# A change to a kernel

A Trainium2 kernel in raw Bass. Each change is traced through the code before it is run; then its result is given, and at the end why.

## The inputs

The reference program's inputs, by name, type and shape:

~~~text
L0_attn_x: float32 [8, 512, 256]
L0_attn_Wq: float32 [256, 256]
L0_attn_Wk: float32 [256, 256]
L0_attn_Wv: float32 [256, 256]
L0_ffn_gate_w: float32 [16, 256]
L0_ffn_w1: float32 [16, 256, 1024]
L0_ffn_w2: float32 [16, 1024, 256]
L1_attn_in_proj_w: float32 [1024, 256]
L1_attn_conv1d_w: float32 [512, 4]
L1_attn_conv1d_b: float32 [512]
L1_attn_x_proj_w: float32 [48, 512]
L1_attn_dt_proj_w: float32 [512, 16]
L1_attn_dt_proj_b: float32 [512]
L1_attn_A_log: float32 [512, 16]
L1_attn_D_param: float32 [512]
L1_attn_out_proj_w: float32 [256, 512]
L1_ffn_weight: float32 [256, 256]
L1_ffn_bias: float32 [256]
~~~

## The kernel

This version passes the check below. Parts that the changes do not touch are left out, as marked.

~~~python
from contextlib import ExitStack
import concourse.bass as bass
from concourse import mybir
F32 = mybir.dt.float32
BF16 = mybir.dt.bfloat16
I32 = mybir.dt.int32
U32 = mybir.dt.uint32
ALU = mybir.AluOpType
ACT = mybir.ActivationFunctionType
AX = mybir.AxisListType
P = 128
BATCH, SEQ, DM = 8, 512, 256
TT = SEQ // P
NT = BATCH * TT
KD = DM // P
HEADS, HD = 16, 16
GH = 4
GROUPS = HEADS // GH
VW = 32
EXPERTS, HID = 16, 1024
HC = HID // P
CAP = int(1.25 * BATCH * SEQ / EXPERTS)
SLOTS = EXPERTS * CAP
SLOT_TILES = [(0, P), (P, P), (2 * P, CAP - 2 * P)]
DI = 512
DC = DI // P
NS = 16
DTR = 16
TAPS = 4
NG = 4
EPS = 1e-5
SCALE = HD ** -0.5
QB = 32
NBLK = DM // QB
GRID_MAX = 7.5
K_PARTS = [0, 1, 2, 0, 1, 0]
Q_PARTS = [0, 0, 0, 1, 1, 2]
STACK = HD * len(K_PARTS)
MROWS = 3
def route_block(nc, io, sb):
    with ExitStack() as ctx:
        def buf(name, shape, dt=F32):
            return ctx.enter_context(nc.sbuf_tensor(name, shape, dt))
        def sem(name):
            return ctx.enter_context(nc.semaphore(name))
# ... lines 46 to 68 left out
        xt_ps = ctx.enter_context(nc.psum_tensor("xt_ps1", [P, KD, SEQ], F32))
        lg_ps = ctx.enter_context(nc.psum_tensor("lg_ps", [P, TT, EXPERTS], F32))
        cum_ps = ctx.enter_context(nc.psum_tensor("cum_ps", [P, NT, EXPERTS], F32))
        tot_ps = ctx.enter_context(nc.psum_tensor("tot_ps", [P, NT, EXPERTS], F32))
# ... lines 73 to 91 left out
        with nc.Block() as block:
            @block.sync
            def _(sp):
# ... lines 95 to 103 left out
                for r in range(0, SLOTS, rows):
                    sp.dma_start(io["dispatch"][r:r + rows, :].rearrange("(p r) d -> p (r d)", p=P),
                                 zeros[:, :]).then_inc(zero_filled, 16)
                sp.dma_start(io["expert_out"][SLOTS:SLOTS + P, :], zeros[:, 0:DM]).then_inc(zero_filled, 16)
                sp.wait_ge(zero_filled, 16 * (SLOTS // rows + 1))
            @block.vector
            def _(dve):
                nc.vector.memset(ones[:, :], 1.0)
                nc.vector.memset(zero_nt[:, :], 0.0)
                nc.vector.memset(power[:, :], -0.5).then_inc(pow_set, 1)
                dve.wait_ge(x_loaded, 16 * BATCH)
                with dve.Fori(0, BATCH) as b:
                    dve.drain()
# ... lines 117 to 126 left out
                with dve.Fori(0, BATCH) as b:
# ... lines 128 to 133 left out
                    n.then_inc(xn_ready, 1)
                dve.wait_ge(logits_copied, BATCH)
                nc.vector.tensor_reduce(top[:, :], logits[:, :, :], AX.X, ALU.max)
                dve.drain()
# ... lines 138 to 179 left out
            def _(pool):
# ... lines 181 to 185 left out
                pool.wait_ge(slots_ready, 1)
                pool.wait_ge(xn_kept, BATCH + 1)
                pool.wait_ge(zero_filled, 16 * (SLOTS // (zeros.shape[1] // DM * P) + 1))
                for t in range(NT):
# ... lines 190 to 194 left out
            def _(act):
                act.sem_inc(xt_copied, 1)
                act.sem_inc(xn_kept, 1)
                with act.Fori(0, BATCH) as b:
                    act.wait_ge(xn_ready, b + 1)
                    nc.scalar.activation(sb["xn"][:, bass.ds(b * TT, TT), :], xn_cur[:, :, :], ACT.Copy).then_inc(xn_kept, 1)
# ... lines 201 to 208 left out
            def _(pe):
                pe.wait_ge(const_loaded, 64)
                with pe.Fori(0, BATCH) as b:
                    pe.wait_ge(xn_ready, b + 1)
                    for k in range(KD):
# ... lines 214 to 229 left out
def attend_block(nc, io, sb):
    with ExitStack() as ctx:
        def buf(name, shape, dt=F32):
            return ctx.enter_context(nc.sbuf_tensor(name, shape, dt))
        def sem(name):
            return ctx.enter_context(nc.semaphore(name))
# ... lines 236 to 241 left out
        rope_c = buf("rope_c", [P, 2, SEQ])
        parts = buf("parts", [P, 3, 4, SEQ], BF16)
        q_st = buf("q_st", [P, HEADS, SEQ], BF16)
        k_st = buf("k_st", [P, HEADS, SEQ], BF16)
        v = buf("v", [P, TT, HEADS, VW])
        m = buf("m", [P, 2, TT, GH])
        nil = buf("nil", [P, TT, GH])
# ... lines 249 to 256 left out
        w1 = buf("w1", [P, 2, KD, HID])
        w2 = buf("w2", [P, 2, HC, DM])
        rows = buf("rows", [P, 2, len(SLOT_TILES), DM])
        rows_t = buf("rows_t", [P, KD, CAP])
        hid = buf("hid", [P, HC, CAP])
        e_out = buf("e_out", [P, 2, len(SLOT_TILES), DM])
        rope_s = e_out[:, :, :, :].rearrange("p i j d -> p (i j d)")[:, 0:2 * SEQ].rearrange("p (u t) -> p u t", t=SEQ)
        ps = ctx.enter_context(nc.psum_tensor("ps2", [P, 8, SEQ], F32))
        const_loaded = sem("const_loaded2")
        set_up = sem("set_up2")
        xn_copied = sem("xn_copied2")
        xt_done = sem("xt_done2")
        xt_copied = sem("xt_copied2")
        qk_done = sem("qk_done")
        rope_done = sem("rope_done")
        parts_ready = sem("parts_ready")
        parts_stored = sem("parts_stored")
        stacked = sem("stacked")
        v_done = sem("v_done")
        v_copied = sem("v_copied")
        s_done = sem("s_done")
        s_reduced = sem("s_reduced")
        m_split = sem("m_split")
        m_turned = sem("m_turned")
        m_row_ready = sem("m_row_ready")
        m_stored = sem("m_stored")
        m_placed = sem("m_placed")
        st_done = sem("st_done")
        prob_ready = sem("prob_ready")
        pv_done = sem("pv_done")
        o_copied = sem("o_copied")
# ... lines 288 to 295 left out
        hid_done = sem("hid_done")
        hid_ready = sem("hid_ready")
        e_done = sem("e_done")
        e_copied = sem("e_copied")
        e_stored = sem("e_stored")
        ST = [0, 2]
        S0 = 4
        PV = 6
        TURN = 7
        V0 = 2
        ROWS = [0, 0]
        HIDE = [2, 2]
        E_OUT = [(4, 5), (6, 3)]
        STEPS = 2 * TT
        ALL = GROUPS * STEPS
        LOOK = 15
        PB = 5
        PVS = ALL // 2
        PROJECT_AT = [21, 22, 24, 25]
        NEXT = 18
        TURN_AT = [(g + 1) * STEPS - LOOK + 2 for g in range(1, GROUPS)]
        TILES = len(SLOT_TILES)
        with nc.Block() as block:
            @block.sync
            def _(sp):
                sp.dma_start(attn_w[:, :, :], io["attn_w"].rearrange("(k p) c -> p k c", p=P)).then_inc(const_loaded, 16)
                sp.dma_start(cos[:, :], io["cos"]).then_inc(const_loaded, 16)
                sp.dma_start(sin[:, :], io["sin"]).then_inc(const_loaded, 16)
                sp.sem_inc(x1_stored, 16)
                def load_expert(i, e):
                    sp.dma_start(w1[:, i, :, :], io["w1"][e].rearrange("(k p) h -> p k h", p=P)).then_inc(w_loaded[i], 16)
                    sp.dma_start(w2[:, i, :, :], io["w2"][e].rearrange("(k p) d -> p k d", p=P)).then_inc(w_loaded[i], 16)
                    for j, (s0, n) in enumerate(SLOT_TILES):
                        sp.dma_start(rows[0:n, i, j, :], io["dispatch"][bass.ds(e * CAP + s0, n), :]).then_inc(w_loaded[i], 16)
                def sequence(b, more):
                    sp.wait_ge(parts_ready, b * 2 + 2)
                    for part in range(3):
                        sp.dma_start(io["parts"][part].rearrange("u p t -> p u t"), parts[:, part, :, :]).then_inc(parts_stored, 16)
                    sp.wait_ge(v_done, b * 2 + 2)
                    sp.wait_ge(parts_stored, b * 48 + 48)
                    for st, u0, order in ((q_st, 0, Q_PARTS), (k_st, 2, K_PARTS)):
                        for j, part in enumerate(order):
                            sp.dma_start(st[j * HD:(j + 1) * HD, :, :],
                                         io["parts"][part, u0:u0 + 2].rearrange("u (h d) t -> d (u h) t", d=HD)).then_inc(stacked, 16)
                    sp.wait_ge(x1_ready, b + 1)
                    sp.wait_ge(x1_stored, b * 16 + 16)
                    sp.dma_start(x_res[:, :, :], io["x"][b].rearrange("(t p) c -> p t c", p=P)).then_inc(x_loaded, 16)
                    for i in range(2):
                        for j, (s0, n) in enumerate(SLOT_TILES):
                            sp.wait_ge(e_copied, (2 * b + i) * TILES + j + 1)
                            sp.dma_start(io["expert_out"][bass.ds((2 * b + i) * CAP + s0, n), :], e_out[0:n, i, j, :]).then_inc(e_stored, 16)
                        sp.wait_ge(e_stored, (2 * b + i + 1) * TILES * 16)
                        if more:
                            load_expert(i, 2 * b + 2 + i)
                        if i == 0:
                            place_maxima(b, 0)
                    for g in range(1, GROUPS):
                        place_maxima(b, g)
                    sp.wait_ge(x1_ready, b + 2)
                    sp.dma_start(io["x1"][b], att[:, :, :]).then_inc(x1_stored, 16)
                def place_maxima(b, g):
                    sp.wait_ge(m_row_ready, b * GROUPS + g + 1)
                    sp.dma_start(io["maxima"], m_row[:, :]).then_inc(m_stored, 16)
                    sp.wait_ge(m_stored, (b * GROUPS + g + 1) * 16)
                    sp.dma_start(q_st[STACK:STACK + MROWS, g * GH:(g + 1) * GH, :],
                                 io["maxima"].rearrange("(r h) t -> r h t", h=GH)).then_inc(m_placed, 16)
                for i in range(2):
                    load_expert(i, i)
                with sp.Fori(0, BATCH - 1) as b:
                    sequence(b, True)
                sequence(BATCH - 1, False)
                sp.wait_ge(x1_stored, BATCH * 16 + 16)
                sp.wait_ge(e_stored, EXPERTS * TILES * 16)
            @block.gpsimd
            def _(pool):
                nc.gpsimd.memset(v[:, :, :, HD:VW], 0.0)
                pool.drain()
                nc.gpsimd.memset(v[:, :, :, HD:HD + 1], 1.0)
                pool.drain()
                nc.gpsimd.memset(k_st[STACK:P, :, :], -1.0)
                pool.drain()
                nc.gpsimd.memset(nil[:, :, :], 0.0)
# ... lines 378 to 380 left out
                nc.gpsimd.memset(sb["pick"][:, :, :], 0.0)
                for part in range(3):
                    pool.drain()
                    nc.gpsimd.affine_select(out=sb["pick"][:, :, :], in_=sb["pick"][:, :, :], compare_op=ALU.not_equal, fill=1.0,
                                            base=-part * 2 * NS, pattern=[[-1, 2 * NS], [0, P]], channel_multiplier=1)
                pool.drain()
                pool.sem_inc(x1_ready, 1)
                with pool.Fori(0, BATCH) as b:
                    for g in range(GROUPS):
                        pool.wait_ge(s_reduced, 2 * (b * ALL + (g + 1) * STEPS))
                        pool.wait_ge(m_turned, b * GROUPS + g + 1)
                        top = m[:, g % 2, :, :]
# ... lines 393 to 407 left out
            def _(act):
                def copy_turned(b):
                    for k in range(KD):
                        act.wait_ge(xt_done, b * KD + k + 1)
                        nc.scalar.activation(xn_t[:, k, :], ps[:, S0 + k, :], ACT.Copy).then_inc(xt_copied, 1)
                copy_turned(0)
                with act.Fori(0, BATCH) as b:
                    for i in range(2):
                        act.wait_ge(v_done, b * 2 + i + 1)
                        nc.scalar.activation(v[:, 2 * i:2 * i + 2, :, 0:HD],
                                             ps[:, V0 + i, :].rearrange("p (t h d) -> p t h d", t=2, d=HD), ACT.Copy).then_inc(v_copied, 1)
                    for i in range(2):
                        for k in range(KD):
                            act.wait_ge(rows_turned, (2 * b + i) * KD + k + 1)
                            nc.scalar.activation(rows_t[:, k, :], ps[:, ROWS[i] + k, 0:CAP], ACT.Copy).then_inc(rows_copied, 1)
                        for h in range(HC):
                            act.wait_ge(hid_done, (2 * b + i) * HC + h + 1)
                            nc.scalar.activation(hid[:, h, :], ps[:, HIDE[i] + h % 2, 0:CAP], ACT.Relu).then_inc(hid_ready, 1)
                    def take_maxima(g):
                        act.wait_ge(m_turned, b * GROUPS + g + 2)
                        if g:
                            act.wait_ge(m_stored, (b * GROUPS + g) * 16)
                        nc.scalar.activation(m_row[:, :], ps[0:MROWS * GH, TURN, :], ACT.Copy).then_inc(m_row_ready, 1)
                    def take_values(g):
                        act.wait_ge(pv_done, b * PVS + (g + 1) * TT)
                        nc.scalar.activation(o_sb[:, :], ps[:, PV, :], ACT.Copy).then_inc(o_copied, 1)
                    take_maxima(0)
                    for n in range(ALL):
                        act.wait_ge(st_done, b * ALL + n + 1)
                        if n >= PB:
                            act.wait_ge(pv_done, b * PVS + (n - PB) // 2 + 1)
                        nc.scalar.activation(prob[:, n % PB, :, :], ps[:, ST[n % 2]:ST[n % 2] + 2, :], ACT.Exp,
                                             scale=SCALE).then_inc(prob_ready, 1)
                        if n > 2 and n % STEPS == 2:
                            take_values(n // STEPS - 1)
                        if n == NEXT + 1:
                            copy_turned(b + 1)
# ... lines 445 to 448 left out
            def _(dve):
                dve.sem_inc(o_scaled, 1)
                dve.wait_ge(const_loaded, 48)
                def rope(b, side):
                    for i in range(2):
                        u = 2 * side + i
                        dve.wait_ge(qk_done, b * 4 + u + 1)
                        nc.vector.tensor_tensor(rope_c[:, i, :], ps[:, S0 + u % 2, :], cos[:, :], ALU.mult)
                        nc.vector.stream_shuffle(rope_s[:, i, :], ps[:, S0 + u % 2, :], [c ^ 1 for c in range(32)]).then_inc(rope_done, 1)
                    dve.drain()
                    nc.vector.tensor_tensor(rope_s[:, :, :], rope_s[:, :, :], sin[:, :].unsqueeze(1).broadcast_to([P, 2, SEQ]), ALU.mult)
                    dve.drain()
                    nc.vector.tensor_tensor(rope_c[:, :, :], rope_c[:, :, :], rope_s[:, :, :], ALU.add)
                    dve.drain()
                    hi, mid, lo = (parts[:, p, 2 * side:2 * side + 2, :] for p in range(3))
                    nc.vector.tensor_copy(hi, rope_c[:, :, :])
                    dve.drain()
                    nc.vector.tensor_tensor(rope_s[:, :, :], rope_c[:, :, :], hi, ALU.subtract)
                    dve.drain()
                    nc.vector.tensor_copy(mid, rope_s[:, :, :])
                    dve.drain()
                    nc.vector.tensor_tensor(lo, rope_s[:, :, :], mid, ALU.subtract).then_inc(parts_ready, 1)
                    dve.drain()
                rope(0, 0)
                rope(0, 1)
                with dve.Fori(0, BATCH) as b:
                    def take_expert(i):
                        for j, (s0, n) in enumerate(SLOT_TILES):
                            if j % 2 == 0:
                                dve.wait_ge(e_done, (2 * b + i) * 2 + j // 2 + 2)
                            nc.vector.tensor_copy(e_out[0:n, i, j, :], ps[0:n, E_OUT[i][j // 2], (j % 2) * DM:(j % 2) * DM + DM]).then_inc(e_copied, 1)
                    def finish(g):
                        dve.wait_ge(o_turned, b * GROUPS + g + 1)
                        o = ps[:, TURN, :].rearrange("p (t h d) -> p t h d", t=TT, d=VW)
                        nc.vector.reciprocal(inv[:, :, :], o[:, :, :, HD])
                        dve.drain()
                        for t in range(TT):
                            r = nc.vector.tensor_tensor(
                                att[:, t, g * GH * HD:(g + 1) * GH * HD].rearrange("p (h d) -> p h d", d=HD),
                                o[:, t, :, 0:HD], inv[:, t, :].unsqueeze(2).broadcast_to([P, GH, HD]), ALU.mult)
                        r.then_inc(o_scaled, 1)
                        dve.drain()
                    take_expert(0)
                    for n in range(ALL):
                        g, s = n // STEPS, n % STEPS
                        qt, pair = s // 2, s % 2
                        if s == 0 and g >= 2:
                            dve.wait_ge(m_split, b * GROUPS + g - 1)
                        for i in range(2):
                            dve.wait_ge(s_done, 2 * (b * ALL + n) + i + 1)
                            nc.vector.tensor_reduce(m[:, g % 2, qt, 2 * pair + i:2 * pair + i + 1], ps[:, S0 + i, :], AX.X,
                                                    ALU.max).then_inc(s_reduced, 1)
                        if n == LOOK - 1:
                            take_expert(1)
                        if n == 3 * STEPS + 1:
                            finish(0)
                    finish(1)
                    rope(b + 1, 0)
                    finish(2)
                    finish(3)
                    rope(b + 1, 1)
            @block.tensor
            def _(pe):
                pe.wait_ge(const_loaded, 48)
                pe.sem_inc(e_done, 1)
                pe.sem_inc(m_turned, 1)
                pe.wait_ge(set_up, 1)
                def turn_tokens(b):
                    pe.wait_ge(xn_copied, b + 1)
                    for k in range(KD):
                        for t in range(TT):
                            x = nc.tensor.transpose(ps[:, S0 + k, t * P:(t + 1) * P], xn_cur[:, t, k * P:(k + 1) * P],
                                                    sb["ident"][:, :])
                        x.then_inc(xt_done, 1)
                def project(b, u):
                    if u == 0:
                        pe.wait_ge(xt_copied, b * KD + KD)
                    elif u >= 2:
                        pe.wait_ge(rope_done, b * 4 + u - 1)
                    for k in range(KD):
                        x = nc.tensor.matmul(ps[:, S0 + u % 2, :], attn_w[:, k, u * P:(u + 1) * P], xn_t[:, k, :],
                                             start=(k == 0), stop=(k == KD - 1))
                    x.then_inc(qk_done, 1)
                turn_tokens(0)
                for u in range(4):
                    project(0, u)
                with pe.Fori(0, BATCH) as b:
                    for t in range(TT):
                        for k in range(KD):
                            x = nc.tensor.matmul(ps[:, V0 + t // 2, (t % 2) * DM:(t % 2) * DM + DM], xn_t[:, k, t * P:(t + 1) * P],
                                                 attn_w[:, k, 2 * DM:3 * DM], start=(k == 0), stop=(k == KD - 1))
                        if t % 2:
                            x.then_inc(v_done, 1)
                    def turn_rows(i):
                        pe.wait_ge(w_loaded[i], (b + 1) * 16 * (2 + TILES))
                        for k in range(KD):
                            for j, (s0, n) in enumerate(SLOT_TILES):
                                x = nc.tensor.transpose(ps[:, ROWS[i] + k, s0:s0 + n], rows[0:n, i, j, k * P:(k + 1) * P], sb["ident"][0:n, 0:n])
                            x.then_inc(rows_turned, 1)
                    def hide(i, h):
                        if h == 0:
                            pe.wait_ge(rows_copied, (2 * b + i + 1) * KD)
                        if h >= 2:
                            pe.wait_ge(hid_ready, (2 * b + i) * HC + h - 1)
                        for k in range(KD):
                            x = nc.tensor.matmul(ps[:, HIDE[i] + h % 2, 0:CAP], w1[:, i, k, h * P:(h + 1) * P], rows_t[:, k, :],
                                                 start=(k == 0), stop=(k == KD - 1))
                        x.then_inc(hid_done, 1)
                    def expert_out(i, j):
                        if j == 0:
                            pe.wait_ge(hid_ready, (2 * b + i + 1) * HC)
                        s0, n = SLOT_TILES[j]
                        for h in range(HC):
                            x = nc.tensor.matmul(ps[0:n, E_OUT[i][j // 2], (j % 2) * DM:(j % 2) * DM + DM], hid[:, h, s0:s0 + n],
                                                 w2[:, i, h, :], start=(h == 0), stop=(h == HC - 1))
                        if j:
                            x.then_inc(e_done, 1)
                    def scores(n, i):
                        g, s = n // STEPS, n % STEPS
                        qt, pair = s // 2, s % 2
                        if n:
                            pe.wait_ge(s_reduced, 2 * (b * ALL + n) + i - 1)
                        h = g * GH + 2 * pair + i
                        nc.tensor.matmul(ps[:, S0 + i, :], q_st[0:STACK, h, qt * P:(qt + 1) * P], k_st[0:STACK, h, :],
                                         start=True, stop=True).then_inc(s_done, 1)
                    def turn_maxima(g):
                        pe.wait_ge(m_split, b * GROUPS + g + 1)
                        if g == GROUPS - 1:
                            pe.wait_ge(o_scaled, b * GROUPS + 2)
                        for t in range(TT):
                            x = nc.tensor.matmul(ps[0:MROWS * GH, TURN, t * P:(t + 1) * P],
                                                 m_parts[:, t, :, :].rearrange("p r h -> p (r h)"), ident16[:, :],
                                                 start=True, stop=True)
                        x.then_inc(m_turned, 1)
                    def scores_t(n):
                        g, s = n // STEPS, n % STEPS
                        kt, pair = s // 2, s % 2
                        if n >= 2:
                            pe.wait_ge(prob_ready, b * ALL + n - 1)
                        if s == 0:
                            pe.wait_ge(m_placed, (b * GROUPS + g + 1) * 16)
                        for i in range(2):
                            h = g * GH + 2 * pair + i
                            x = nc.tensor.matmul(ps[:, ST[n % 2] + i, :], k_st[0:STACK + MROWS, h, kt * P:(kt + 1) * P],
                                                 q_st[0:STACK + MROWS, h, :], start=True, stop=True)
                        x.then_inc(st_done, 1)
                    def weigh(k):
                        g, kt = k // TT, k % TT
                        pe.wait_ge(prob_ready, b * ALL + 2 * k + 2)
                        if kt == 0 and g:
                            pe.wait_ge(o_copied, b * GROUPS + g)
                        for r in range(GH):
                            x = nc.tensor.matmul(ps[r * VW:(r + 1) * VW, PV, :], v[:, kt, g * GH + r, :],
                                                 prob[:, (2 * k + r // 2) % PB, r % 2, :], start=(kt == 0), stop=(kt == TT - 1))
                        x.then_inc(pv_done, 1)
                    def turn_values(g):
                        pe.wait_ge(o_copied, b * GROUPS + g + 1)
                        pe.wait_ge(m_row_ready, b * GROUPS + min(g + 3, GROUPS))
                        if g:
                            pe.wait_ge(o_scaled, b * GROUPS + g + 1)
                        for t in range(TT):
                            x = nc.tensor.transpose(ps[:, TURN, t * P:(t + 1) * P], o_sb[:, t * P:(t + 1) * P], sb["ident"][:, :])
                        x.then_inc(o_turned, 1)
                    turn_rows(0)
                    pe.wait_ge(v_copied, b * 2 + 2)
                    for h in range(HC):
                        hide(0, h)
                    pe.wait_ge(rope_done, b * 4 + 4)
                    for j in range(TILES):
                        expert_out(0, j)
                    pe.wait_ge(stacked, (b + 1) * 16 * 2 * len(K_PARTS))
                    pe.wait_ge(e_copied, (2 * b + 1) * TILES)
                    for n in range(LOOK):
                        scores(n, 0)
                        scores(n, 1)
                        if n == 0:
                            turn_rows(1)
                        elif n <= HC:
                            hide(1, n - 1)
                        elif n <= HC + TILES:
                            expert_out(1, n - HC - 1)
                        if n == STEPS + 1:
                            turn_maxima(0)
                    pe.wait_ge(e_copied, (2 * b + 2) * TILES)
                    for n in range(ALL):
                        scores_t(n)
                        if n + LOOK < ALL:
                            scores(n + LOOK, 0)
                        if n >= 4 and n % 2 == 0:
                            weigh((n - 4) // 2)
                        g, s = n // STEPS, n % STEPS
                        if g and s == 3:
                            turn_values(g - 1)
                        if n + LOOK < ALL:
                            scores(n + LOOK, 1)
                        if n + 1 in TURN_AT:
                            turn_maxima(TURN_AT.index(n + 1) + 1)
                        if n == NEXT:
                            pe.wait_ge(s_reduced, 2 * ALL * (b + 1))
                            turn_tokens(b + 1)
                        elif n in PROJECT_AT:
                            project(b + 1, PROJECT_AT.index(n))
                    weigh(PVS - 2)
                    weigh(PVS - 1)
                    turn_values(GROUPS - 1)
def mix_block(nc, io, sb):
    with ExitStack() as ctx:
        def buf(name, shape, dt=F32):
            return ctx.enter_context(nc.sbuf_tensor(name, shape, dt))
        def sem(name):
            return ctx.enter_context(nc.semaphore(name))
        in_w = buf("in_w", [P, KD, 2 * DI])
        conv_w = buf("conv_w", [P, DC, TAPS])
# ... lines 662 to 697 left out
        ps = ctx.enter_context(nc.psum_tensor("ps3", [P, 8, SEQ], F32))
        SPREAD, TURN = 4, 6
# ... lines 700 to 745 left out
        CONSTS = 11
        PIECES = NS // NG * DC
        UNITS = PIECES
        HALVES = 2
        def run(eng, step):
            step(0, lambda K, k: k, True, False)
            with eng.Fori(0, (BATCH - 2) // 2) as i:
                step(1, lambda K, k: i * (2 * K) + (K + k), False, False)
                step(0, lambda K, k: i * (2 * K) + (2 * K + k), False, False)
            step(1, lambda K, k: (BATCH - 1) * K + k, False, True)
        def after(at):
            return lambda K, k: at(K, K + k)
        def before(at):
            return lambda K, k: at(K, k - K)
        FIRST = lambda K, k: k
        FINAL = lambda K, k: (BATCH - 1) * K + k
# ... lines 762 to 792 left out
        QUANT_STEPS = 10
        with nc.Block() as block:
            @block.sync
            def _(sp):
# ... lines 797 to 804 left out
                def load(b, src):
                    sp.wait_ge(xn_ready, b(1, 1))
                    sp.wait_ge(res_ready, b(1, 1))
                    sp.dma_start(x2[:, :, :], src).then_inc(x1_loaded, 16)
                def store(b, par, dst):
                    sp.wait_ge(out_ready, b(HALVES, HALVES))
                    sp.dma_start(dst.rearrange("(t p) c -> p t c", p=P), res[:, par, :, :]).then_inc(out_stored, 16)
# ... lines 812 to 821 left out
                for b in range(2 * pairs, BATCH):
                    store(at(b), b % 2, io["out"][b])
                    if b + 3 < BATCH:
                        load(at(b + 2), io["x1"][b + 3])
                sp.wait_ge(out_stored, BATCH * 16)
            @block.gpsimd
            def _(pool):
                def gather(f, first):
                    if not first:
                        pool.wait_ge(x2_ready, f(1, 0))
                    nc.gpsimd.tensor_copy(slot_cur[:, :], sb["slot"][:, bass.ds(f(TT, 0), TT)])
                    nc.gpsimd.tensor_copy(gate_cur[:, :], sb["gate"][:, bass.ds(f(TT, 0), TT)]).then_inc(slot_ready, 1)
                    pool.drain()
                    for t in range(TT):
                        nc.gpsimd.indirect_dma_start(e_rows[:, t, :], None, io["expert_out"],
                                                     bass.IndirectOffsetOnAxis(slot_cur[:, t:t + 1].bitcast(U32), 0)).then_inc(e_gathered, 16)
                def root(f):
                    pool.wait_ge(var_ready, f(1, 1))
                    nc.gpsimd.tensor_tensor(rstd[:, :], rstd[:, :], neg_half[:, :], ALU.pow).then_inc(rstd_ready, 1)
                def add_bias(f, par, stored):
                    if stored:
                        pool.wait_ge(out_stored, f(16, -16))
                    pool.wait_ge(x2_ready, f(1, 1))
                    nc.gpsimd.tensor_tensor(res[:, par, :, :], x2[:, :, :], bias[:, :].unsqueeze(1).broadcast_to([P, TT, DM]),
                                            ALU.add).then_inc(res_ready, 1)
                def scale_input(f, par):
                    pool.wait_ge(delta_ready, f(1, 1))
                    nc.gpsimd.tensor_tensor(du[:, par, :, :], delta[:, par, :, :], u[:, :, :], ALU.mult)
                    pool.drain()
# ... lines 851 to 895 left out
                def copy_turned(f, par):
                    for k in range(KD):
                        act.wait_ge(xt_done, f(KD, k + 1))
                        nc.scalar.activation(xn_t[:, par, k, :], ps[:, TURN + k, :], ACT.Copy).then_inc(xt_copied, 1)
                def take_x(f, c):
                    act.wait_ge(in_done, f(DC, c + 1))
                    bank = ps[:, TURN + c % 2, :]
                    nc.scalar.activation(x_pad[:, c, TAPS - 1:], bank, ACT.Copy)
                    nc.scalar.activation(u[:, c, :], bank, ACT.Identity, scale=conv_w[:, c, TAPS - 1:TAPS],
                                         bias=conv_b[:, c, :]).then_inc(in_taken, 1)
                def silu_u(f):
                    act.wait_ge(conv_done, f(DC, DC))
                    nc.scalar.activation(u[:, :, :], u[:, :, :], ACT.Silu).then_inc(u_ready, 1)
                def copy_dt(f):
                    act.wait_ge(xp_done, f(1, 1))
                    nc.scalar.activation(dt_low[:, :], ps[2 * NS:2 * NS + DTR, TURN, :], ACT.Copy).then_inc(dt_copied, 1)
                def take_dt(f, par, c):
                    act.wait_ge(dt_done, f(DC, c + 1))
                    nc.scalar.activation(delta[:, par, c, :], ps[:, TURN + 1 - c % 2, :], ACT.Identity, bias=dt_b[:, c, :]).then_inc(dt_taken, 1)
                def log_part(par):
                    act.drain()
                    nc.scalar.activation(du[:, par, :, :], delta[:, par, :, :], ACT.Abs)
                    act.drain()
                    nc.scalar.activation(du[:, par, :, :], du[:, par, :, :], ACT.Exp, scale=-1.0)
                    act.drain()
                    nc.scalar.activation(du[:, par, :, :], du[:, par, :, :], ACT.Ln, bias=1.0).then_inc(log_ready, 1)
                def copy_unit(at, n, first):
                    g, i = n // 4, n % 4
                    act.wait_ge(bc_done, at(UNITS, n + 1))
                    if g >= 2 or not first:
                        act.wait_ge(read_ready if i >= 2 else drive_ready, at(PIECES, 4 * (g - 1)))
                    nc.scalar.activation(bc[:, g % 2, i // 2, 2 * (i % 2):2 * (i % 2) + 2, :], ps[:, SPREAD:SPREAD + 2, :],
                                         ACT.Copy).then_inc(bc_ready, 1)
                def copy_quant(at, par):
                    for k in range(KD):
                        act.wait_ge(quant_turned, at(KD, k + 1))
                        nc.scalar.activation(quant_t[:, par, k, :], ps[:, TURN + k, :], ACT.Copy).then_inc(quant_copied, 1)
                def take_z(at, c):
                    act.wait_ge(z_done, at(DC, c + 1))
                    nc.scalar.activation(sz[:, c, :], ps[:, TURN + 1 - c % 2, :], ACT.Copy).then_inc(z_taken, 1)
# ... lines 936 to 992 left out
            def _(dve):
                def add_experts(f):
                    dve.wait_ge(slot_ready, f(1, 1))
                    dve.wait_ge(x1_loaded, f(16, 16))
                    dve.wait_ge(e_gathered, f(TT * 16, TT * 16))
                    for t in range(TT):
                        r = nc.vector.scalar_tensor_tensor(x2[:, t, :], e_rows[:, t, :], gate_cur[:, t:t + 1], x2[:, t, :],
                                                           ALU.mult, ALU.add)
                    r.then_inc(x2_ready, 1)
                    dve.drain()
                    for t in range(TT):
                        nc.vector.bn_stats(stats[:, t, :], x2[:, t, :])
                def variance():
                    dve.drain()
                    for t in range(TT):
                        nc.vector.bn_aggr(moments[:, t, :], stats[:, t, :])
                    dve.drain()
                    nc.vector.tensor_scalar(rstd[:, :], moments[:, :, 1], EPS, None, ALU.add).then_inc(var_ready, 1)
                def normalise(f):
                    dve.wait_ge(rstd_ready, f(1, 1))
                    for t in range(TT):
                        r = nc.vector.tensor_scalar(xn[:, t, :], x2[:, t, :], moments[:, t, 0:1], rstd[:, t:t + 1],
                                                    ALU.subtract, ALU.mult)
                    r.then_inc(xn_ready, 1)
                def convolve(f, c):
                    dve.wait_ge(in_taken, f(DC, c + 1))
                    for k in range(TAPS - 1):
                        if k:
                            dve.drain()
                        r = nc.vector.scalar_tensor_tensor(u[:, c, :], x_pad[:, c, k:k + SEQ], conv_w[:, c, k:k + 1],
                                                           u[:, c, :], ALU.mult, ALU.add)
                    r.then_inc(conv_done, 1)
                def split_bc(f, par):
                    dve.wait_ge(xp_done, f(1, 1))
                    dve.wait_ge(dt_copied, f(1, 1))
                    raw = ps[0:2 * NS, TURN, :]
                    nc.vector.tensor_copy(bc_parts[0:2 * NS, par, :], raw)
                    dve.drain()
                    nc.vector.tensor_tensor(bc_rest, raw, bc_parts[0:2 * NS, par, :], ALU.subtract)
                    dve.drain()
                    nc.vector.tensor_copy(bc_mid[:, :], bc_rest)
                    dve.drain()
                    nc.vector.tensor_copy(bc_parts[2 * NS:4 * NS, par, :], bc_mid[:, :])
                    nc.vector.tensor_tensor(bc_parts[4 * NS:6 * NS, par, :], bc_rest, bc_mid[:, :], ALU.subtract).then_inc(bc_split, 1)
                def softplus(f, par):
                    dve.wait_ge(log_ready, f(1, 1))
                    nc.vector.scalar_tensor_tensor(delta[:, par, :, :], delta[:, par, :, :], 0.0, du[:, par, :, :],
                                                   ALU.max, ALU.add).then_inc(delta_ready, 1)
                def read(at, n):
                    g = n // DC
                    dve.wait_ge(state_ready, at(PIECES, n + 1))
                    if n % DC == 0:
                        dve.wait_ge(bc_ready, at(UNITS, 4 * g + 4))
                    nc.vector.tensor_tensor(work[:, n % 4, :, :], work[:, n % 4, :, :], bc[:, g % 2, 1, :, :], ALU.mult).then_inc(read_ready, 1)
                def gate_y(at, c):
                    dve.wait_ge(summed, at(PIECES, PIECES - DC + c + 1))
                    dve.wait_ge(sz_ready, at(1, 1))
                    nc.vector.tensor_tensor(sz[:, c, :], ps[:, c, :], sz[:, c, :], ALU.mult).then_inc(y_ready, 1)
                def finish(at, par, h):
                    dve.wait_ge(out_done, at(HALVES, h + 1))
                    half = res[:, par, 2 * h:2 * h + 2, :]
                    nc.vector.tensor_tensor(half, half, ps[:, TURN + h, :].rearrange("p (t d) -> p t d", d=DM), ALU.add).then_inc(out_ready, 1)
                def step(par, at, first, last):
                    f, p = after(at), before(at)
# ... lines 1057 to 1122 left out
            def _(pe):
                def turn(src, done):
                    for k in range(KD):
                        for t in range(TT):
                            x = nc.tensor.transpose(ps[:, TURN + k, t * P:(t + 1) * P], src[:, t, k * P:(k + 1) * P], sb["ident"][:, :])
                        x.then_inc(done, 1)
                def in_proj(bank, col, par, done):
                    for k in range(KD):
                        x = nc.tensor.matmul(ps[:, bank, :], in_w[:, k, col:col + P], xn_t[:, par, k, :], start=(k == 0), stop=(k == KD - 1))
                    x.then_inc(done, 1)
                def project_x(f, par, c):
                    if c == 0:
                        pe.wait_ge(xt_copied, f(KD, KD))
                    if c >= 2:
                        pe.wait_ge(in_taken, f(DC, c - 1))
                    in_proj(TURN + c % 2, c * P, par, in_done)
                def project_z(at, par, c):
                    if c >= 2:
                        pe.wait_ge(z_taken, at(DC, c - 1))
                    in_proj(TURN + 1 - c % 2, DI + c * P, par, z_done)
                def project_bc(f):
                    pe.wait_ge(u_ready, f(1, 1))
                    for c in range(DC):
                        x = nc.tensor.matmul(ps[0:2 * NS + DTR, TURN, :], x_w[:, c, :], u[:, c, :], start=(c == 0), stop=(c == DC - 1))
                    x.then_inc(xp_done, 1)
                def project_dt(f):
                    pe.wait_ge(dt_copied, f(1, 1))
                    for c in range(DC):
                        if c == 1:
                            pe.wait_ge(bc_split, f(1, 1))
                        elif c >= 2:
                            pe.wait_ge(dt_taken, f(DC, c - 1))
                        nc.tensor.matmul(ps[:, TURN + 1 - c % 2, :], dt_w[:, c * P:(c + 1) * P], dt_low[:, :],
                                         start=True, stop=True).then_inc(dt_done, 1)
                def spread(at, par, n):
                    g, i = n // 4, n % 4
                    if n == 0:
                        pe.wait_ge(bc_split, at(1, 1))
                    if n or at is not FIRST:
                        pe.wait_ge(bc_ready, at(UNITS, n))
                    for j in range(2):
                        row = (i // 2) * NS + g * NG + 2 * (i % 2) + j
                        x = nc.tensor.matmul(ps[:, SPREAD + j, :], pick[:, row, :], bc_parts[:, par, :], start=True, stop=True)
                    x.then_inc(bc_done, 1)
                def sum_states(at, n):
                    pe.wait_ge(read_ready, at(PIECES, n + 1))
                    for j in range(NG):
                        x = nc.tensor.matmul(ps[:, n % DC, :], sb["ident"][:, :], work[:, n % 4, j, :],
                                             start=False, stop=(n >= PIECES - DC and j == NG - 1))
                    x.then_inc(summed, 1)
                def out_proj(par, t):
                    o = ps[:, TURN + t // 2, (t % 2) * DM:(t % 2) * DM + DM]
                    for c in range(DC):
                        nc.tensor.matmul(o, sz[:, c, t * P:(t + 1) * P], out_w[:, c, :], start=(c == 0), stop=False)
                    for k in range(KD):
                        x = nc.tensor.matmul(o, quant_t[:, par, k, t * P:(t + 1) * P], fw_t[:, k, :], start=False, stop=(k == KD - 1))
                    if t % 2:
                        x.then_inc(out_done, 1)
# ... lines 1181 to 1252 left out
                sum_states(FINAL, PIECES - 1)
                pe.wait_ge(z_taken, BATCH * DC)
                pe.wait_ge(y_ready, BATCH * DC)
                for t in range(TT):
                    out_proj(1, t)
_INS = ["x", "attn_w", "cos", "sin", "gate_t", "w1", "w2", "in_proj_t", "conv_w", "conv_b", "x_proj_t", "dt_proj_t",
        "dt_b", "a_log", "d_param", "out_proj_t", "fw", "fbias", "ident", "tri", "rev"]
def layer_kernel(nc, io):
    io["dispatch"] = nc.dram_tensor("dispatch", (SLOTS, DM), F32, kind="Internal").ap()
    io["expert_out"] = nc.dram_tensor("expert_out", (SLOTS + P, DM), F32, kind="Internal").ap()
    io["parts"] = nc.dram_tensor("qk_parts", (3, 4, P, SEQ), BF16, kind="Internal").ap()
    io["maxima"] = nc.dram_tensor("maxima", (MROWS * GH, SEQ), BF16, kind="Internal").ap()
    io["x1"] = nc.dram_tensor("x1", (BATCH, P, TT, DM), F32, kind="Internal").ap()
    with ExitStack() as ctx:
        sb = {
            "ident": ctx.enter_context(nc.sbuf_tensor("ident_sb", [P, P], F32)),
            "slot": ctx.enter_context(nc.sbuf_tensor("slot_sb", [P, NT], I32)),
            "gate": ctx.enter_context(nc.sbuf_tensor("gate_sb", [P, NT], F32)),
        }
        sb["pick"] = ctx.enter_context(nc.sbuf_tensor("pick_sb", [3 * 2 * NS, 2 * NS, P], BF16))
        with nc.sbuf_tensor("xn_sb", [P, NT + TT, DM], F32) as xn:
# ... lines 1274 to 1277 left out
def layout(inputs):
# ... lines 1279 to 1284 left out
    cos = np.tile(np.repeat(np.cos(ang), 2, axis=-1).T, (P // HD, 1))
    sin = np.tile(np.repeat(np.sin(ang), 2, axis=-1).T, (P // HD, 1))
    sin = sin * np.where(np.arange(P) % 2 == 0, -1.0, 1.0)[:, None]
    chan = lambda a: np.ascontiguousarray(a.reshape(DC, P, -1).transpose(1, 0, 2))
    order = np.concatenate([np.arange(DTR, DTR + 2 * NS), np.arange(DTR)])
    return {
# ... lines 1291 to 1299 left out
        "rev": np.tile(EXPERTS - np.arange(EXPERTS, dtype=np.float32), (P, 1)),
    }
def kernel(**inputs):
    import numpy as np
    import concourse.bacc as bacc
    from concourse.bass_utils import run_bass_kernel_spmd
    nc = bacc.Bacc("TRN2", target_bir_lowering=False, num_devices=1)
    arrays = {f"in_{k}": np.ascontiguousarray(v) for k, v in layout(inputs).items()}
    io = {k: nc.dram_tensor(f"in_{k}", arrays[f"in_{k}"].shape, mybir.dt.from_np(arrays[f"in_{k}"].dtype),
                            kind="ExternalInput").ap() for k in _INS}
    io["out"] = nc.dram_tensor("out_0", (BATCH, SEQ, DM), F32, kind="ExternalOutput").ap()
    layer_kernel(nc, io)
    r = run_bass_kernel_spmd(nc, [arrays], core_ids=[0])
    return r.results[0]["out_0"]
~~~

## The check

Each version is built for the chip and then run in the instruction-level simulator with its race detector on. The run must end, and the outputs must be finite and agree with the reference within bounds. A version can fail by a data race, a semaphore race, a deadlock, NaN or inf, wrong values, a read of memory that it has not written, or a refusal by the build. The simulator fills memory that was never written with NaN and refuses most reads of bytes that still belong to an earlier tile. The race detector takes semaphore waits and drains, with what follows from them, as order. Queue order serves between TensorE's matmuls and transposes, except in the row-tile case below; on another engine it does not order a compute instruction's write after an earlier compute instruction's read, whatever the distance. It also counts as data races, when nothing orders them, two engines on one PSUM bank and 32-partition quadrant, reads included; two matmuls from different row tiles of one tiling mode into one bank and quadrant; and two Pool instructions in which different Q7 cores both read or both write the same 16 partitions, the cores being counted from each operand's start partition. A wait on an engine's compute instruction covers its earlier compute instructions. Most reads of SBUF or PSUM bytes last written under another tensor's name are refused, padding included.

## Change 1, to the kernel above

~~~diff
--- before.py
+++ after.py
@@ -302,9 +302,9 @@
         S0 = 4
         PV = 6
         TURN = 7
-        V0 = 2
-        ROWS = [0, 0]
-        HIDE = [2, 2]
+        V0 = 0
+        ROWS = [2, 0]
+        HIDE = [0, 2]
         E_OUT = [(4, 5), (6, 3)]
         STEPS = 2 * TT
         ALL = GROUPS * STEPS
@@ -328,15 +328,18 @@
                     for j, (s0, n) in enumerate(SLOT_TILES):
                         sp.dma_start(rows[0:n, i, j, :], io["dispatch"][bass.ds(e * CAP + s0, n), :]).then_inc(w_loaded[i], 16)
                 def sequence(b, more):
-                    sp.wait_ge(parts_ready, b * 2 + 2)
-                    for part in range(3):
-                        sp.dma_start(io["parts"][part].rearrange("u p t -> p u t"), parts[:, part, :, :]).then_inc(parts_stored, 16)
+                    for side in range(2):
+                        sp.wait_ge(parts_ready, b * 2 + side + 1)
+                        for part in range(3):
+                            sp.dma_start(io["parts"][part, 2 * side:2 * side + 2].rearrange("u p t -> p u t"),
+                                         parts[:, part, 2 * side:2 * side + 2, :]).then_inc(parts_stored, 16)
                     sp.wait_ge(v_done, b * 2 + 2)
-                    sp.wait_ge(parts_stored, b * 48 + 48)
-                    for st, u0, order in ((q_st, 0, Q_PARTS), (k_st, 2, K_PARTS)):
-                        for j, part in enumerate(order):
-                            sp.dma_start(st[j * HD:(j + 1) * HD, :, :],
-                                         io["parts"][part, u0:u0 + 2].rearrange("u (h d) t -> d (u h) t", d=HD)).then_inc(stacked, 16)
+                    sp.wait_ge(parts_stored, b * 96 + 96)
+                    for half in range(2):
+                        for st, u, order in ((q_st, half, Q_PARTS), (k_st, 2 + half, K_PARTS)):
+                            for j, part in enumerate(order):
+                                sp.dma_start(st[j * HD:(j + 1) * HD, half * HEADS // 2:(half + 1) * HEADS // 2, :],
+                                             io["parts"][part, u].rearrange("(h d) t -> d h t", d=HD)).then_inc(stacked, 16)
                     sp.wait_ge(x1_ready, b + 1)
                     sp.wait_ge(x1_stored, b * 16 + 16)
                     sp.dma_start(x_res[:, :, :], io["x"][b].rearrange("(t p) c -> p t c", p=P)).then_inc(x_loaded, 16)
@@ -500,7 +503,7 @@
                                                     ALU.max).then_inc(s_reduced, 1)
                         if n == LOOK - 1:
                             take_expert(1)
-                        if n == 3 * STEPS + 1:
+                        if n == 3 * STEPS + 2:
                             finish(0)
                     finish(1)
                     rope(b + 1, 0)
@@ -529,16 +532,18 @@
                         x = nc.tensor.matmul(ps[:, S0 + u % 2, :], attn_w[:, k, u * P:(u + 1) * P], xn_t[:, k, :],
                                              start=(k == 0), stop=(k == KD - 1))
                     x.then_inc(qk_done, 1)
-                turn_tokens(0)
-                for u in range(4):
-                    project(0, u)
-                with pe.Fori(0, BATCH) as b:
+                def values():
                     for t in range(TT):
                         for k in range(KD):
                             x = nc.tensor.matmul(ps[:, V0 + t // 2, (t % 2) * DM:(t % 2) * DM + DM], xn_t[:, k, t * P:(t + 1) * P],
                                                  attn_w[:, k, 2 * DM:3 * DM], start=(k == 0), stop=(k == KD - 1))
                         if t % 2:
                             x.then_inc(v_done, 1)
+                turn_tokens(0)
+                for u in range(4):
+                    project(0, u)
+                values()
+                with pe.Fori(0, BATCH) as b:
                     def turn_rows(i):
                         pe.wait_ge(w_loaded[i], (b + 1) * 16 * (2 + TILES))
                         for k in range(KD):
@@ -554,20 +559,22 @@
                             x = nc.tensor.matmul(ps[:, HIDE[i] + h % 2, 0:CAP], w1[:, i, k, h * P:(h + 1) * P], rows_t[:, k, :],
                                                  start=(k == 0), stop=(k == KD - 1))
                         x.then_inc(hid_done, 1)
-                    def expert_out(i, j):
-                        if j == 0:
+                    def expert_out(i, j, hs):
+                        if j == 0 and hs[0] == 0:
                             pe.wait_ge(hid_ready, (2 * b + i + 1) * HC)
                         s0, n = SLOT_TILES[j]
-                        for h in range(HC):
+                        for h in hs:
                             x = nc.tensor.matmul(ps[0:n, E_OUT[i][j // 2], (j % 2) * DM:(j % 2) * DM + DM], hid[:, h, s0:s0 + n],
                                                  w2[:, i, h, :], start=(h == 0), stop=(h == HC - 1))
-                        if j:
+                        if j and h == HC - 1:
                             x.then_inc(e_done, 1)
                     def scores(n, i):
                         g, s = n // STEPS, n % STEPS
                         qt, pair = s // 2, s % 2
                         if n:
                             pe.wait_ge(s_reduced, 2 * (b * ALL + n) + i - 1)
+                        if n == ALL // 2 and i == 0:
+                            pe.wait_ge(stacked, (2 * b + 2) * 16 * 2 * len(K_PARTS))
                         h = g * GH + 2 * pair + i
                         nc.tensor.matmul(ps[:, S0 + i, :], q_st[0:STACK, h, qt * P:(qt + 1) * P], k_st[0:STACK, h, :],
                                          start=True, stop=True).then_inc(s_done, 1)
@@ -615,8 +622,8 @@
                         hide(0, h)
                     pe.wait_ge(rope_done, b * 4 + 4)
                     for j in range(TILES):
-                        expert_out(0, j)
-                    pe.wait_ge(stacked, (b + 1) * 16 * 2 * len(K_PARTS))
+                        expert_out(0, j, range(HC))
+                    pe.wait_ge(stacked, (2 * b + 1) * 16 * 2 * len(K_PARTS))
                     pe.wait_ge(e_copied, (2 * b + 1) * TILES)
                     for n in range(LOOK):
                         scores(n, 0)
@@ -625,19 +632,21 @@
                             turn_rows(1)
                         elif n <= HC:
                             hide(1, n - 1)
-                        elif n <= HC + TILES:
-                            expert_out(1, n - HC - 1)
+                        elif n <= HC + 2 * TILES:
+                            j, half = (n - HC - 1) // 2, (n - HC - 1) % 2
+                            expert_out(1, j, range(half * HC // 2, (half + 1) * HC // 2))
                         if n == STEPS + 1:
                             turn_maxima(0)
-                    pe.wait_ge(e_copied, (2 * b + 2) * TILES)
                     for n in range(ALL):
+                        if n == 1:
+                            pe.wait_ge(e_copied, (2 * b + 2) * TILES)
                         scores_t(n)
                         if n + LOOK < ALL:
                             scores(n + LOOK, 0)
                         if n >= 4 and n % 2 == 0:
                             weigh((n - 4) // 2)
                         g, s = n // STEPS, n % STEPS
-                        if g and s == 3:
+                        if g and s == 4:
                             turn_values(g - 1)
                         if n + LOOK < ALL:
                             scores(n + LOOK, 1)
@@ -649,6 +658,8 @@
                         elif n in PROJECT_AT:
                             project(b + 1, PROJECT_AT.index(n))
                     weigh(PVS - 2)
+                    pe.wait_ge(prob_ready, b * ALL + ALL - 1)
+                    values()
                     weigh(PVS - 1)
                     turn_values(GROUPS - 1)
 def mix_block(nc, io, sb):
~~~

### Trace

1. Hunks, in order.
 - Constants: values go to PSUM banks 0–1 (`V0 = 0`), `ROWS = [2, 0]`, `HIDE = [0, 2]`.
 - `sequence`: parts are stored per side, six DMAs a batch on `parts_stored` with a wait of `b * 96 + 96`. Stacking is split by half, so 24 DMAs per batch on `stacked` instead of 12.
 - DVE: `finish(0)` moves from n=25 to n=26.
 - PE: value projection becomes `values()`, run once before the loop and then near each batch's end.
 - `expert_out` takes a range `hs`. `scores` gains a `stacked` wait at n=16.
 - First stacked wait becomes `(2 * b + 1) * 16 * 2 * len(K_PARTS)`.
 - Expert 1's output is spread over n=9..14. The `e_copied` wait moves to n=1 of the main loop.
 - `turn_values` moves to s=4. `values()` goes between the last two `weigh` calls, behind a `prob_ready` wait.

2. Banks at a batch's start. `values()` fills 0–1, and `turn_rows(0)` fills 2–3. Is ACT still reading 2–3 from Exp n=31 of the previous batch? `weigh(15)` waits for `prob_ready` at `b*32 + 32`, and it precedes the next `turn_rows(0)`. `hide(0, h)` then writes 0–1 behind `v_copied >= b*2 + 2`. `turn_rows(1)` reuses 0–1 after `expert_out(0, 0, ...)` waited for all eight `hid_ready`. `hide(1, h)` uses 2–3 after `rows_copied`. These reuses are ordered.

3. `values()` at the end writes 0–1. Its last reader is Exp n=30, and `prob_ready >= b*32 + 31` covers that. Exp n=31 reads 2–3, so the banks differ. `xn_t` holds batch b+1 since `project(b+1, 0)` waited for `xt_copied`.

4. Can ACT overwrite `v` while `weigh(15)` still reads `v[:, 3, ...]`, now that `v_done` comes before that call? ACT must produce the fourth `o_copied` of the batch, because `turn_values(3)` waits for `b*4 + 4`. The call for g=3 is in the omitted ACT lines, but `take_values` is the printed producer, and it waits for `pv_done >= b*16 + 16`. With that call inside batch b, `weigh(15)` finishes before the next copy of `v`.

5. `sp.wait_ge(v_done, b * 2 + 2)` also kept the stacking DMAs from overwriting `q_st`/`k_st` during the previous batch. The new `values()` follows `scores_t(31)` in the PE queue, and the Trainium skill's TensorE page says matmuls start and complete in program order. The increment therefore still covers those reads.

6. Expert 1 halves: n=9,10 are j=0, n=11,12 are j=1, n=13,14 are j=2, with h ranges 0–3 and 4–7. `start` is set only at h=0, `stop` only at h=7, and `e_done` rises only with the second half. Between halves the other matmuls go to banks 4, 5 and, at n=9, 7, so no flag clear hits bank 6 or 3. The `hid_ready` wait fires at n=9.

7. `e_copied` moved to n=1. `scores_t(0)` writes 0–1, which DVE's expert copy does not read; bank 3 is first rewritten by `scores_t(1)`, after the wait. `scores(15, 1)` at n=0 needs the reduction of (14,1), which precedes `take_expert(1)` on DVE. No cycle arises.

8. Deadlock question for `finish(0)`. It needs `turn_values(0)`, now at PE n=12. Before that, PE issues `scores(27, 0)`, which waits for `s_reduced` of 2·27−1 = 53, meaning (26,0) reduced. DVE has done that before `finish(0)` at n=26. `turn_maxima(3)` at n=18 needs `o_scaled` b*4+2, available after `finish(0)`. `turn_values(1)` at n=20 comes before projections at 21–25, and `turn_values(2)` at 28 needs `finish(1)`, which needs only n=20. Progress holds.

9. Parts stores: each side writes its own two u planes, while `rope(b+1, 1)` writes the other two in SBUF. The final wait of 96 is the whole batch total (6·16). At b=0 it is 96, at b=7 it is 768, the full amount issued, so it is unambiguous. Shapes are [128, 2, 512] on both sides. The old DRAM reads are finished, since `place_maxima(b, 2)` depends on scores past n=16, which waited for both halves.

10. Stacking shapes: destination [16, 8, 512], source `"(h d) t -> d h t"` [16, 8, 512]. Heads 0–7 belong to half 0, and n=16 is the first step with h=8. Legal and correctly indexed.

11. Is the first stacked wait exact? Half 0 issues 2·6 = 12 DMAs, each `.then_inc(stacked, 16)`, giving 192. Half 1 immediately issues 12 more onto the same `stacked`; no wait stands between the halves in `for half in range(2)`. At b=0 the PE waits for 192 while 384 units are in flight. At b=3 it waits for 7·192 = 1344 with up to 1536 issued, and at b=7 for 2880 with up to 3072.

12. Does queue order save it? The Trainium skill's page on DMA says completion is not FIFO per issuing engine, and that two DMAs in flight sharing a semaphore let an early wait pass on the later one's increments, advising one semaphore per in-flight slot. So 192 can consist of eleven half-0 DMAs plus one half-1 DMA. Then `scores(0, 0)` reads `q_st[0:STACK, 0, ...]` while one stack row block may not have landed. The later wait of `(2 * b + 2) * 192` is exact, but it comes at n=16, after steps 0–15 have read.

13. Does another wait order half 0 first? Between the DMAs and `scores(0, 0)`, PE also waits for `e_copied`, which comes from DVE and says nothing about stacking. SP's following waits, on `x1_ready` and `x1_stored`, come after both halves and concern other transfers. Nothing closes it. The earlier code waited for the entire 12-DMA total of each batch, so its value was never ambiguous.

14. Weighing: banks, `v`, and the shifted `finish`/`turn_values` hold on the printed lines. The fault is the partial wait on `stacked`, present in the first batch on every schedule as an ambiguous threshold. Its consequence is also an unordered read of `q_st`/`k_st`, but the cause is a wait that different increments can meet. The forecast is a semaphore race, with a data race on the stacks as the nearest alternative label.

Verdict before the run: it fails with a semaphore race (chance of passing: 6 in 100).

### Result

The version failed with a semaphore race.

~~~text
SemaphoreRace: PE (I-1963) waits for semaphore $128 stacked >= 192, which can be met by SP (I-528) (incremented it to 16), SP (I-529) (incremented it to 32), SP (I-530) (incremented it to 48), SP (I-531) (incremented it to 64), SP (I-532) (incremented it to 80), SP (I-533) (incremented it to 96), SP (I-534) (incremented it to 112), SP (I-535) (incremented it to 128), SP (I-536) (incremented it to 144), SP (I-537) (incremented it to 160), SP (I-538) (incremented it to 176), SP (I-539) (incremented it to 192) and also by SP (I-534) (incremented it to 112), SP (I-535) (incremented it to 128), SP (I-536) (incremented it to 144), SP (I-537) (incremented it to 160), SP (I-538) (incremented it to 176), SP (I-539) (incremented it to 192), SP (I-540) (incremented it to 208), SP (I-541) (incremented it to 224), SP (I-542) (incremented it to 240), SP (I-543) (incremented it to 256), SP (I-544) (inc
~~~

## Trying a fix

Step 11 found it: I-528 to I-539 are half 0's twelve DMAs, while I-534 to I-544 of the alternative, cut there, reach into half 1. A repair can count each half alone; two semaphores keep both halves in flight, and both waits become (b + 1) * 192.

~~~diff
--- before.py
+++ after.py
@@ -272,5 +272,5 @@
         parts_ready = sem("parts_ready")
         parts_stored = sem("parts_stored")
-        stacked = sem("stacked")
+        stacked = [sem(f"stacked{i}") for i in range(2)]
         v_done = sem("v_done")
         v_copied = sem("v_copied")
@@ -340,5 +340,5 @@
                             for j, part in enumerate(order):
                                 sp.dma_start(st[j * HD:(j + 1) * HD, half * HEADS // 2:(half + 1) * HEADS // 2, :],
-                                             io["parts"][part, u].rearrange("(h d) t -> d h t", d=HD)).then_inc(stacked, 16)
+                                             io["parts"][part, u].rearrange("(h d) t -> d h t", d=HD)).then_inc(stacked[half], 16)
                     sp.wait_ge(x1_ready, b + 1)
                     sp.wait_ge(x1_stored, b * 16 + 16)
@@ -575,5 +575,5 @@
                             pe.wait_ge(s_reduced, 2 * (b * ALL + n) + i - 1)
                         if n == ALL // 2 and i == 0:
-                            pe.wait_ge(stacked, (2 * b + 2) * 16 * 2 * len(K_PARTS))
+                            pe.wait_ge(stacked[1], (b + 1) * 16 * 2 * len(K_PARTS))
                         h = g * GH + 2 * pair + i
                         nc.tensor.matmul(ps[:, S0 + i, :], q_st[0:STACK, h, qt * P:(qt + 1) * P], k_st[0:STACK, h, :],
@@ -624,5 +624,5 @@
                     for j in range(TILES):
                         expert_out(0, j, range(HC))
-                    pe.wait_ge(stacked, (2 * b + 1) * 16 * 2 * len(K_PARTS))
+                    pe.wait_ge(stacked[0], (b + 1) * 16 * 2 * len(K_PARTS))
                     pe.wait_ge(e_copied, (2 * b + 1) * TILES)
                     for n in range(LOOK):
~~~

Each wait now equals everything issued on its semaphore so far. The next batch's increments follow `v_done` from `values()`, which PE issues after both waits, so they cannot fill either count. One more semaphore is needed, a small risk. The larger risk is a fault the first message hid: `weigh(15)` against the next copy into `v` rests on the left-out `take_values(3)`, and the moved `turn_values` and `finish(0)` rest on left-out ACT and Pool lines. Chance of passing: 84 in 100.

The patched version passed the check.

The run confirms that the split stacking passes once each half is counted alone; the patched version was not run on a chip. The patch cures the fault. It adds no wait, keeps both halves in flight together and gives up only one more semaphore. `parts_stored` needs no such split, as its one wait takes the whole 96 of a batch. The moved banks, `values()` and `turn_values` passed together; none was tested alone.

## Why change 1 failed

The rule comes from the Trainium skill's DMA page: completion is not FIFO per issuing engine. Among DMA increments on one semaphore, one that a wait does not count is safe only if it is ordered after the wait or after the increments counted. Before the change one wait took all 12 DMAs of a batch, and the next 12 stood behind `sp.wait_ge(v_done, b * 2 + 2)`.

A chip would be exposed too: the page reports stale reads on trn2 from two in-flight DMAs sharing a semaphore.

The trace in hindsight. Step 11 decided it: 12 DMAs per half, with no wait between the halves. Steps 12 and 13 tied that to the completion rule and to the unprotected reads of `q_st` and `k_st`. Step 4 rests partly on left-out ACT lines for the last `take_values`, and says so. The patched version keeps the moved banks, `values()`, `finish(0)` and `turn_values`, so the check accepts them together there; that settles nothing about a chip. The data race named as the alternative label has the same cause, and separate semaphores remove it.

To carry over. When a wait takes only part of the DMA increments made on a semaphore, as after a change that splits one awaited batch of DMAs, check that each increment it does not count is ordered after the wait or after the increments it counts; if one is ordered after neither, the count does not identify the part waited for.
